# A change to a kernel

A Trainium2 kernel in Tile for eight cores. Each change is traced through the code before it is run; then its result is given, and at the end why.

## The inputs

From the reference program:

~~~python
kernel_name = 'mk_seq_preln_d1_jaxref_r4_bfd567'
~~~

The reference program's inputs, by name, type and shape, before any split over the cores:

~~~text
L0_attn_x: bfloat16 [2, 2048, 512]
L0_attn_CQ_w: bfloat16 [128, 512]
L0_attn_CQ_b: bfloat16 [128]
L0_attn_CQC_w: bfloat16 [0, 128]
L0_attn_CQC_b: bfloat16 [0]
L0_attn_CQR_w: bfloat16 [128, 512]
L0_attn_CQR_b: bfloat16 [128]
L0_attn_CKV_w: bfloat16 [128, 512]
L0_attn_CKV_b: bfloat16 [128]
L0_attn_CKR_w: bfloat16 [128, 512]
L0_attn_CKR_b: bfloat16 [128]
L0_attn_CKC_w: bfloat16 [0, 128]
L0_attn_CKC_b: bfloat16 [0]
L0_attn_CV_w: bfloat16 [128, 128]
L0_attn_CV_b: bfloat16 [128]
L0_attn_OUT_w: bfloat16 [512, 128]
L0_attn_OUT_b: bfloat16 [512]
L0_ffn_gate_w: bfloat16 [8, 512]
L0_ffn_w1: bfloat16 [8, 512, 352]
L0_ffn_w2: bfloat16 [8, 352, 512]
L0_ffn_w3: bfloat16 [8, 512, 352]
L0_ffn_sw1: bfloat16 [512, 352]
L0_ffn_sw2: bfloat16 [352, 512]
L0_ffn_sw3: bfloat16 [512, 352]
~~~

## The kernel

This version passes the check below. Parts that the changes do not touch are left out, as marked.

~~~python
import numpy as np
from contextlib import ExitStack
import concourse.bass as bass
from concourse import mybir
from concourse.masks import make_identity
F = mybir.dt.float32
B = mybir.dt.bfloat16
E = mybir.EngineType
A = mybir.ActivationFunctionType
ALU = mybir.AluOpType
AX = mybir.AxisListType
GROUP = [list(range(8))]
H = 352
HP = 384
CAP = 64
I32 = mybir.dt.int32
SHIFT = 296.0
BOUND2 = 350464.0
NORM2 = 900.0
FORCE = 0
def input_shard_spec():
    return {"L0_attn_x": ("core_a", ("core_b", "hbm"), None)}
def rope_tables():
    inv = 1.0 / 10000.0 ** (np.arange(0, 128, 2, dtype=np.float32) / np.float32(128))
    ang = np.arange(2048, dtype=np.float32)[None, :] * inv.astype(np.float32)[:, None]
    ang = np.concatenate([ang, ang], 0).astype(np.float64)
    sign = np.where(np.arange(128) < 64, -1.0, 1.0)[:, None]
    return np.stack([np.cos(ang), np.sin(ang) * sign], 1).astype(np.float32)
def kernel(tc, ins, outs):
# ... lines 30 to 36 left out
    SYNC = mybir.DependencyInfo(mybir.DependencyClass.Sync, mybir.DependencyReason.DATA)
    def after(later, earlier):
        tc.add_manual_dep(later.ins, earlier.ins.name, SYNC, reason="order")
    with ExitStack() as es:
        sb = es.enter_context(tc.sbuf_pool(name="sb", bufs=1))
        wk = es.enter_context(tc.sbuf_pool(name="wk", bufs=2))
        pS = es.enter_context(tc.psum_pool(name="pS", bufs=2))
        pA = es.enter_context(tc.psum_pool(name="pA", bufs=1))
        pH = es.enter_context(tc.psum_pool(name="pH", bufs=3))
        xs = sb.tile([128, 4, 512], B, name="xs")
        xv = g["x"][0].rearrange("(j p) d -> p j d", p=128)
        for j in (0, 2):
            nc.sync.dma_start(out=xs[:, j : j + 2, :], in_=xv[:, j : j + 2, :])
        wnat = sb.tile([128, 3, 512], B, name="wnat", tag="t_wnat")
        for i, n in enumerate(("CKR_w", "CQR_w", "CKV_w")):
            nc.sync.dma_start(out=wnat[:, i, :], in_=g[n][:, :])
        zer = sb.tile([128, 512], B, name="zer")
        nc.vector.memset(zer[:], 0.0)
        mhalf = sb.tile([128, 1], F, name="mhalf")
        nc.vector.memset(mhalf[:], -0.5)
        ones = sb.tile([1, 128], B, name="ones")
        nc.vector.memset(ones[:], 1.0)
        warm = sb.tile([128, 2], F, name="warm")
        nc.scalar.activation(warm[:, 0:1], mhalf[:], A.Gelu)
        ident = sb.tile([128, 128], B, name="ident")
        make_identity(nc, ident[:])
        cs = sb.tile([128, 2, 512], F, name="cs", tag="t_cs")
        nc.gpsimd.dma_start(out=cs[:], in_=tab[:, :].rearrange("p (t s) -> p t s", t=2)[:, :, bass.ds(sh0, 512)])
        rows = sb.tile([1, 1024], B, name="rows")
        for i, n in enumerate(("CKR_b", "CQR_b", "CKV_b", "CV_b")):
            nc.sync.dma_start(out=rows[:, 128 * i : 128 * i + 128], in_=g[n].rearrange("(o p) -> o p", o=1))
        cvn = sb.tile([128, 128], B, name="cvn")
        nc.sync.dma_start(out=cvn[:], in_=g["CV_w"][:, :])
        nc.sync.dma_start(out=rows[:, 512:1024], in_=g["OUT_b"].rearrange("(o p) -> o p", o=1))
        own = sb.tile([128, 4, 128], B, name="own")
        nc.sync.dma_start(out=own[:], in_=g["OUT_w"].rearrange("(k p) c -> p k c", p=128))
        gwn = sb.tile([8, 512], B, name="gwn")
        nc.sync.dma_start(out=gwn[:], in_=g["gate_w"][:, :])
        Va = sb.tile([128, 8, 4, 32], B, name="Va")
        QT = sb.tile([128, 8, 512], B, name="QT")
        KT = sb.tile([128, 8, 512], B, name="KT")
        nc.vector.memset(KT[:, 0:4], 0.0)
        nc.vector.memset(QT[:, 0:4], 0.0)
        def norm(src, dst):
            st = wk.tile([128, 6], F, name="st")
            mv = wk.tile([128, 2], F, name="mv")
            rs = wk.tile([128, 1], F, name="rs")
            nc.vector.bn_stats(st[:], src)
            nc.vector.bn_aggr(mv[:], st[:])
            nc.vector.tensor_scalar(rs[:], mv[:, 1:2], 1e-5, None, op0=ALU.add)
            p = nc.gpsimd.tensor_tensor(rs[:], rs[:], mhalf[:], op=ALU.pow)
            nc.vector.tensor_scalar(dst, src, mv[:, 0:1], rs[:], op0=ALU.subtract, op1=ALU.mult)
            return p
        def tr(n):
            return pH.tile([128, n, 128], B, name="tr", tag="h")
        dummy = pA.tile([128, 512], F, name="dummy", tag="acc")
        def keep_busy(n, rhs):
            for _ in range(n):
                nc.tensor.matmul(dummy[:], zer[:, 0:128], rhs, start=True, stop=True)
        keep_busy(10, zer[:])
        wT = sb.tile([128, 5, 4, 128], B, name="wT", tag="t_wT")
# ... lines 98 to 106 left out
        xnT = sb.tile([128, 4, 512], B, name="xnT", tag="t_xnT")
        for j in range(4):
            xn = wk.tile([128, 512], B, name="xn")
# ... lines 110 to 118 left out
        bp = pH.tile([128, 5], F, name="bp", tag="h")
# ... lines 120 to 124 left out
        bias = sb.tile([128, 5], F, name="bias")
        nc.scalar.copy(bias[:], bp[:])
        cvT = sb.tile([128, 128], B, name="cvT")
# ... lines 128 to 130 left out
        cvb = sb.tile([128, 128], F, name="cvb")
        t = pH.tile([128, 128], F, name="pcvb", tag="h")
        nc.tensor.matmul(t[:], ones[:], rows[:, 384:512], start=True, stop=True)
        nc.scalar.copy(cvb[:], t[:])
        def proj(pool, tag, i):
            p = pool.tile([128, 512], F, name="pp", tag=tag)
            for k in range(4):
                nc.tensor.matmul(p[:], wT[:, i, k], xnT[:, k], start=k == 0, stop=k == 3)
            return p
        hm = sb.tile([128, 8], B, name="hm")
# ... lines 141 to 143 left out
        qk = sb.tile([128, 2, 512], B, name="qk")
        gelus = []
        ckv = sb.tile([128, 512], B, name="ckv")
        for i in range(2):
            pp = proj(pS, "s", i)
            tt = wk.tile([128, 2, 512], F, name="tt", tag="big")
# ... lines 150 to 156 left out
        vs = sb.tile([128, 8, 4, 32], B, name="vs")
        nc.gpsimd.memset(vs[:, :, :, 16:32], 0.0)
        nc.gpsimd.memset(vs[:, :, :, 16:17], 1.0)
        pv = pH.tile([128, 4, 128], F, name="pv", tag="h")
# ... lines 161 to 165 left out
        sq = sb.tile([128, 2, 512], B, name="sq")
# ... lines 167 to 169 left out
        w1 = sb.tile([128, 9, 4, HP], B, name="w1")
        w3 = sb.tile([128, 9, 4, HP], B, name="w3")
        w2 = sb.tile([128, 9, 3, 512], B, name="w2")
# ... lines 173 to 188 left out
        tri = sb.tile([128, 128], B, name="tri")
        nc.gpsimd.memset(tri[:], 1.0)
        nc.gpsimd.affine_select(out=tri[:], in_=tri[:], pattern=[[1, 128]], compare_op=ALU.is_gt, fill=0.0, base=0, channel_multiplier=-1)
        causal = sb.tile([128, 128], B, name="causal")
        nc.gpsimd.tensor_tensor(causal[:], tri[:], ident[:], op=ALU.add)
        slot = sb.tile([128, 128], F, name="slot")
        nc.gpsimd.iota(slot[:], pattern=[[1, 128]], base=-128, channel_multiplier=0, allow_small_or_imprecise_dtypes=True)
        slotb = sb.tile([128, 128], B, name="slotb")
        nc.gpsimd.tensor_copy(slotb[:], slot[:])
        owT = sb.tile([128, 4, 128], B, name="owT")
        gT = sb.tile([128, 4, 8], B, name="gT")
        ob = sb.tile([128, 512], B, name="ob")
        identf = sb.tile([128, 128], F, name="identf")
# ... lines 202 to 204 left out
        ao = sb.tile([128, 4, 8, 16], B, name="ao")
        mx = sb.tile([128, 3], F, name="mx")
        fl = sb.tile([1, 8], F, name="fl")
        ints = sb.tile([1, 8], I32, name="ints")
        flg = sb.tile([128, 3], F, name="flg")
        allf = sb.tile([128, 8, 3], F, name="allf")
        CORE = [E.PE, E.Activation, E.DVE, E.Pool]
        tail_mask = sb.tile([128, 128], F, name="tail_mask")
        nc.gpsimd.memset(tail_mask[:], 0.0)
        nc.gpsimd.affine_select(out=tail_mask[:], in_=tail_mask[:], pattern=[[-1, 128]], compare_op=ALU.is_ge, fill=-3e38, base=0, channel_multiplier=1)
        def true_max():
            m = wk.tile([128, 32, 32], B, name="rowmax", tag="big")
            nc.vector.memset(m[:], 0.0)
            keep = wk.tile([128, 1], F, name="keep")
            nc.vector.memset(keep[:], 1.0)
            nc.gpsimd.affine_select(out=keep[:], in_=keep[:], pattern=[[0, 1]], compare_op=ALU.not_equal, fill=0.0, base=-16, channel_multiplier=1)
            nc.gpsimd.affine_select(out=keep[:], in_=keep[:], pattern=[[0, 1]], compare_op=ALU.not_equal, fill=0.0, base=-80, channel_multiplier=1)
            for b in range(2):
                for qt in range(16):
                    c = 16 * b + qt
                    nk = (qt + 1) * 128
                    part = wk.tile([128, 6], F, name="part")
                    q = Qv[64 * b : 64 * b + 16, qt // 4, qt % 4, :]
                    for n, k0 in enumerate(range(0, nk, 512)):
                        w = min(512, nk - k0)
                        p = pS.tile([128, 2, 512], F, name="s", tag="s")
                        nc.tensor.matmul(p[:, 0, 0:w], q, KT[64 * b : 64 * b + 16, k0 // 512, 0:w], start=True, stop=True)
                        if k0 + w == nk:
                            d = wk.tile([128, 128], F, name="diag")
                            nc.vector.tensor_tensor(d[:], p[:, 0, w - 128 : w], tail_mask[:], op=ALU.add)
                            nc.vector.tensor_reduce(part[:, 5:6], d[:], axis=AX.X, op=ALU.max)
                            w -= 128
                        if w:
                            nc.vector.tensor_reduce(part[:, n : n + 1], p[:, 0, 0:w], axis=AX.X, op=ALU.max)
                        else:
                            nc.vector.tensor_copy(part[:, n : n + 1], part[:, 5:6])
                    nn = -(-nk // 512)
                    nc.vector.tensor_copy(part[:, nn : nn + 1], part[:, 5:6])
                    nc.vector.tensor_reduce(m[:, c, 16:17], part[:, 0 : nn + 1], axis=AX.X, op=ALU.max, negate=True)
            for i in range(4):
                t = pH.tile([128, 4, 128], B, name="mT", tag="h")
                for b in range(2):
                    for q in range(4):
                        nc.tensor.transpose(t[64 * b : 64 * b + 32, q], m[:, 16 * b + 4 * i + q], ident[:])
                for r in (0, 64):
                    nc.vector.scalar_tensor_tensor(
                        QT[r : r + 32, i], QT[r : r + 32, i], keep[r : r + 32], t[r : r + 32].rearrange("p q f -> p (q f)"), op0=ALU.mult, op1=ALU.add)
        tasks = []
        class Task:
            def __init__(self, eng, cost, fn, deps=(), acq=(), rel=(), prio=0.0, mode="f"):
                self.eng, self.cost, self.fn, self.mode, self.prio = eng, cost, fn, mode, prio
                self.deps = [d for d in deps if d is not None]
                self.acq, self.rel, self.end, self.slots = acq, rel, None, {}
                tasks.append(self)
        T = Task
        def copier(cost, dst, src, deps, acq=(), rel=(), prio=0.0):
            t = T("AV", cost, None, deps, acq, rel, prio)
            t.fn = lambda: (nc.vector.tensor_copy if t.eng == "V" else nc.scalar.copy)(dst(), src())
            return t
        sizes = {"s": 2, "a": 1, "h": 3, "pt": 4, "xc": 2, "gs": 8, "gg": 4, "yb": 1, "sw": 2, "allr": 2}
        def emit_in_order():
            for t in tasks:
                if t.fn:
                    t.fn()
            tasks.clear()
        def emit_scheduled():
            rings = {k: [] for k in sizes}
            free = {"P": 0.0, "A": 0.0, "V": 0.0, "G": 0.0}
            mode = "f"
            left = list(enumerate(tasks))
            while left:
                cands = []
                for n, t in left:
                    if any(d.end is None for d in t.deps):
                        continue
                    start = 0.0
                    ok = True
                    for k in t.acq:
                        ring = rings[k]
                        if len(ring) >= sizes[k]:
                            r = ring[len(ring) - sizes[k]]
                            if r[0] is None:
                                ok = False
                                break
                            start = max(start, r[0] + 0.2)
                    if not ok:
                        continue
                    for e in ("A", "V") if t.eng == "AV" else (t.eng,):
                        at = start
                        for d in t.deps:
                            at = max(at, d.end + (0.0 if d.eng is None else 0.06 if d.eng == e == "P" else 0.13 if d.eng == e else 0.2 if d.eng == "P" else 0.17))
                        if e:
                            at = max(at, free[e])
                        cands.append((at, n, t, e))
                assert cands, [(t.eng, t.acq) for _, t in left[:20]]
                first = min(c[0] for c in cands)
                near = [c for c in cands if c[0] <= first + 0.02]
                start, n, t, e = min(near, key=lambda c: (c[2].prio, c[1]))
                if t.eng == "AV":
                    both = [c for c in cands if c[2] is t]
                    start, e = min((c[0] + t.cost[c[3] == "V"], c[3]) for c in both)
                    t.eng, t.cost = e, t.cost[e == "V"]
                    start -= t.cost
                cost = t.cost
                if t.eng == "P" and t.mode != mode:
                    cost += 0.1
                    mode = t.mode
                t.end = start + cost
                if t.eng:
                    free[t.eng] = t.end
                for k in t.acq:
                    slot = [None]
                    rings[k].append(slot)
                    t.slots[k] = slot
                for owner, k in t.rel:
                    owner.slots[k][0] = t.end
                if t.fn:
                    t.fn()
                left.remove((n, t))
            tasks.clear()
        start_of, here, su = {}, {}, []
        oTs = [wk.tile([128, 2, 128], B, name="oT", bufs=4) for _ in range(4)]
        def attention(j):
            fill = bool(here)
            pr = 10 * j + 5
            d = {}
            lo = lambda kt: max(0, -(-(kt - j) // 4))
            groups, kt = [], 0
            while kt < 13 + j:
                n = {4: 1, 3: 1, 2: 2, 1: 4}[4 - lo(kt)]
                groups.append(list(range(kt, min(kt + n, 13 + j))))
                kt += n
            def unit(g, kts):
                i0 = lo(kts[0])
                na = 4 - i0
                n = len(kts)
                def S():
                    st = d["s", g] = pS.tile([128, 2, 512], F, name="s", tag="s")
                    sv = st[:, :, 0 : n * na * 128].rearrange("p b (n f) -> p b n f", n=n)
                    if fill and j < 1:
                        w = 256 if j == 0 else 256
                        for b in range(2):
                            nc.tensor.matmul(st[:, b, 0:w], zer[64 * b : 64 * b + 64, 0:128], zer[64 * b : 64 * b + 64, 0:w], start=True, stop=True)
                    for q, kt in enumerate(kts):
                        for b in range(2):
                            nc.tensor.matmul(
                                sv[:, b, q], Kv[64 * b : 64 * b + 64, kt // 4, kt % 4, :], Qv[64 * b : 64 * b + 64, i0:4, j, :], start=True, stop=True)
                def X():
                    pt = d["p", g] = wk.tile([128, 2, n, na, 128], B, name="pt", bufs=4)
                    nc.scalar.activation(pt[:].rearrange("p b n a f -> p b (n a f)"), d["s", g][:, :, 0 : n * na * 128], A.Exp, scale=0.25)
                def M(q):
                    pt = d["p", g]
                    if fill:
                        nc.vector.tensor_tensor(pt[:, :, q, 0], pt[:, :, q, 0], causal[:, None, :].to_broadcast([128, 2, 128]), op=ALU.mult)
                        return
                    nc.gpsimd.affine_select(
                        out=pt[:, :, q, 0], in_=pt[:, :, q, 0], pattern=[[0, 2], [1, 128]], compare_op=ALU.is_ge, fill=0.0, base=0, channel_multiplier=-1)
                def V():
                    if g == 0:
                        d["a"] = pA.tile([128, 2, 128], F, name="acc", tag="acc")
# ... lines 365 to 388 left out
        Ar = sb.tile([128, 4, 8, 16], B, name="Ar")
        x1 = sb.tile([128, 4, 512], F, name="x1")
        xh = sb.tile([128, 4, 512], B, name="xh", tag="t_cs")
        xhT = sb.tile([128, 4, 4, 128], B, name="xhT", tag="t_wT")
        sel = sb.tile([128, 4, 8, CAP], B, name="sel", tag="t_xnT")
        swT = sb.tile([128, 4, 4, 128], B, name="swT", tag="t_wnat")
        res = sb.tile([128, 4, 512], B, name="res")
        allr = sb.tile([128, 2, 8, 512], B, name="allr")
        tps = sb.tile([128, 4, 8, 1], B, name="tps")
        cbs = sb.tile([128, 4, 8, 1], B, name="cbs")
        ov = sb.tile([128, 4, 8], F, name="ov")
        base = sb.tile([128, 5, 8], F, name="base")
        nc.gpsimd.memset(base[:, 0], 0.0)
        hot = sb.tile([128, 8], F, name="hot")
        hs_ = sb.tile([128, 4], F, name="hs_")
        flh = sb.tile([1, 8], F, name="flh")
        names = sb.tile([1, 8], F, name="names")
        nc.gpsimd.iota(names[:], pattern=[[1, 8]], base=0, channel_multiplier=0, allow_small_or_imprecise_dtypes=True)
        onesq = sb.tile([128, 128], B, name="onesq")
        nc.gpsimd.memset(onesq[:], 1.0)
        def setup(dep):
            d = {}
            def P1():
                d["o"] = pH.tile([128, 4, 128], B, name="tr", tag="h")
                for k in range(4):
                    nc.tensor.transpose(d["o"][:, k], own[:, k], ident[:])
            def P2():
                d["g"] = pH.tile([128, 4, 8], B, name="tg", tag="h")
                for k in range(4):
                    nc.tensor.transpose(d["g"][:, k], gwn[:, k * 128 : (k + 1) * 128], ident[0:8, 0:8])
            def P3():
                d["b"] = pH.tile([128, 512], F, name="pob", tag="h")
                nc.tensor.matmul(d["b"][:], ones[:], rows[:, 512:1024], start=True, stop=True)
# ... lines 422 to 426 left out
        def norms(dep):
            d = {}
            def P():
                nb = d["nb"] = pH.tile([128, 2, 8, 4], F, name="nb", tag="h")
                for i in range(2):
                    for j in range(4):
                        nc.tensor.matmul(nb[:, i, :, j], sq[:, i, j * 128 : j * 128 + 128], hm[:], start=True, stop=True)
            a = T("G", 2.2, lambda: nc.gpsimd.tensor_tensor(sq[:], qk[:], qk[:], op=ALU.mult), [dep], prio=90)
            p = T("P", 0.25, P, [a], ["h"], prio=90)
            return T("V", 0.25, lambda: nc.vector.tensor_reduce(flg[:, 0:2], d["nb"][:].rearrange("p i s j -> p i (s j)"), axis=AX.X, op=ALU.max), [p], rel=[(p, "h")], prio=90)
        def verdict(dep):
            d = {}
            def P():
                d["t"] = pH.tile([1, 3, 128], F, name="mt", tag="h")
                for i in range(3):
                    nc.tensor.transpose(d["t"][:, i], mx[:, i : i + 1], identf[:])
            def V1():
                nc.vector.tensor_reduce(fl[:, 0:3], d["t"][:], axis=AX.X, op=ALU.max)
            def V2():
                nc.vector.tensor_tensor(fl[:, 3:4], fl[:, 0:1], fl[:, 1:2], op=ALU.mult)
                nc.vector.tensor_scalar(fl[:, 4:6], fl[:, 0:2], NORM2, None, op0=ALU.is_gt)
            def V3():
                nc.vector.scalar_tensor_tensor(fl[:, 3:4], fl[:, 3:4], BOUND2, fl[:, 2:3], op0=ALU.is_gt, op1=ALU.max)
            def V4():
                nc.vector.tensor_reduce(fl[:, 0:1], fl[:, 3:6], axis=AX.X, op=ALU.max)
            t = T("V", 0.2, lambda: nc.vector.tensor_reduce(mx[:], allf[:].rearrange("p r f -> p f r"), axis=AX.X, op=ALU.max), [dep], prio=230)
# ... lines 453 to 457 left out
        def post(j, at_done, base_done=None, fresh=True):
            pr = 10 * j + 6
            d = {}
            def P1():
                d["o"] = pH.tile([128, 2, 2, 2, 32], B, name="ot", tag="h")
                for i in range(2):
                    nc.tensor.transpose(d["o"][:, i].rearrange("p b r c -> p (b r c)"), oTs[j][:, i], ident[:])
            def V1():
                o = d["o"]
                rd = wk.tile([128, 2, 2, 2, 1], F, name="rd")
                nc.vector.reciprocal(rd[:], o[:, :, :, :, 16:17])
                for b in range(2):
                    nc.vector.tensor_tensor(
                        ao[:, j, 4 * b : 4 * b + 4].rearrange("p (h r) c -> p h r c", h=2), o[:, :, b, :, 0:16],
                        rd[:, :, b].to_broadcast([128, 2, 2, 16]), op=ALU.mult)
            def G1():
                with tc.collective(replica_groups=GROUP, shared_outs=[Ar[:, j]], sems=1) as cc:
                    n = cc.remote_dma_broadcast_einops(Ar[:, j], ao[:, j], remote_sem=cc.sems[0], rearrange="R P S F -> S P R F")
                    cc.wait_inc(cc.sems[0], n, acquire=[Ar[:, j]])
            def P2():
                d["t"] = pH.tile([128, 1, 128], B, name="tr", tag="h")
                nc.tensor.transpose(d["t"][:, 0], Ar[:, j].rearrange("p r c -> p (r c)"), ident[:])
            def V2():
                d["at"] = wk.tile([128, 128], B, name="at")
                i = nc.vector.tensor_copy(d["at"][:], d["t"][:, 0])
                if fresh:
                    load_weights(i, *{0: (5, 6), 1: (7,)}.get(j, ()))
            def P3():
                d["p"] = pH.tile([128, 512], F, name="o", tag="h")
                nc.tensor.matmul(d["p"][:], d["at"][:], owT[:].rearrange("p k c -> p (k c)"), start=True, stop=True)
            def V3():
                nc.vector.tensor_add(x1[:, j], d["p"][:], x1[:, j])
                st = wk.tile([128, 6], F, name="st")
                mv = d["mv"] = wk.tile([128, 2], F, name="mv")
                rs = d["rs"] = wk.tile([128, 1], F, name="rs")
                nc.vector.bn_stats(st[:], x1[:, j])
                nc.vector.bn_aggr(mv[:], st[:])
                nc.vector.tensor_scalar(rs[:], mv[:, 1:2], 1e-5, None, op0=ALU.add)
            def G3():
                nc.gpsimd.tensor_tensor(d["rs"][:], d["rs"][:], mhalf[:], op=ALU.pow)
            def V4():
                nc.vector.tensor_scalar(xh[:, j], x1[:, j], d["mv"][:, 0:1], d["rs"][:], op0=ALU.subtract, op1=ALU.mult)
            def P4():
                d["t4"] = pH.tile([128, 4, 128], B, name="tr", tag="h")
                for k in range(4):
                    nc.tensor.transpose(d["t4"][:, k], xh[:, j, k * 128 : (k + 1) * 128], ident[:])
            def P5():
                d["lg"] = pH.tile([128, 8], F, name="lg", tag="h")
                for k in range(4):
                    nc.tensor.matmul(d["lg"][:], xhT[:, j, k], gT[:, k], start=k == 0, stop=k == 3)
            def A5():
                d["sg"] = wk.tile([128, 8], F, name="sg")
                nc.scalar.activation(d["sg"][:], d["lg"][:], A.Tanh, scale=0.5)
            def V5():
                l = wk.tile([128, 8], F, name="l")
                m8 = wk.tile([128, 8], F, name="m8")
                d["ms"] = wk.tile([128, 8], B, name="ms")
                nc.vector.tensor_copy(l[:], d["lg"][:])
                nc.vector.max(m8[:], l[:])
                nc.vector.tensor_scalar(d["ms"][:], l[:], m8[:, 1:2], None, op0=ALU.is_ge)
            def P6():
                d["ps"] = pH.tile([128, 2, 8], F, name="ps", tag="h")
                nc.tensor.matmul(d["ps"][:, 0], tri[:], d["ms"][:], start=True, stop=True)
                nc.tensor.matmul(d["ps"][:, 1], onesq[:], d["ms"][:], start=True, stop=True)
            def V6():
                tp = tps[:, j]
                nc.vector.scalar_tensor_tensor(tp[:, :, 0], d["ms"][:], -128.0, d["ps"][:, 0], op0=ALU.mult, op1=ALU.add)
                nc.vector.tensor_scalar(ov[:, j], d["ps"][:, 1], -float(CAP), 0.0, op0=ALU.add, op1=ALU.max)
                nc.vector.tensor_tensor(
                    sel[:, j], slotb[:, None, 0:CAP].to_broadcast([128, 8, CAP]), tp.to_broadcast([128, 8, CAP]), op=ALU.is_equal)
            def V7():
                sg = d["sg"]
                dn = wk.tile([128, 1], F, name="dn")
                nc.vector.scalar_tensor_tensor(sg[:], sg[:], 1.0, d["ms"][:], op0=ALU.add, op1=ALU.mult)
                nc.vector.tensor_reduce(dn[:], sg[:], axis=AX.X, op=ALU.add)
                nc.vector.tensor_scalar(dn[:], dn[:], 2e-20, 0.8, op0=ALU.add, op1=ALU.mult)
                nc.vector.reciprocal(dn[:], dn[:])
                nc.vector.tensor_scalar(cbs[:, j, :, 0], sg[:], dn[:], None, op0=ALU.mult)
            def G7():
                d["sw"] = wk.tile([128, 8, CAP], B, name="sw")
                nc.gpsimd.tensor_tensor(d["sw"][:], sel[:, j], cbs[:, j].to_broadcast([128, 8, CAP]), op=ALU.mult)
                nc.gpsimd.tensor_tensor(base[:, j + 1], base[:, j], ov[:, j], op=ALU.add)
            p1 = T("P", 0.13, P1, [at_done], ["h"], prio=pr)
# ... lines 541 to 550 left out
            p4 = T("P", 0.22, P4, [v4], ["h"], prio=pr)
            v4b = copier((0.48, 0.33), lambda: xhT[:, j], lambda: d["t4"][:], [p4], rel=[(p4, "h")], prio=pr)
            p5 = T("P", 0.1, P5, [v4b], ["h"], prio=pr)
            a5 = T("A", 0.06, A5, [p5], prio=pr)
            v5 = T("V", 0.54, V5, [p5, a5], rel=[(p5, "h")], prio=pr)
            p6 = T("P", 0.06, P6, [v5], ["h"], prio=pr)
            v6 = T("V", 0.81, V6, [p6], rel=[(p6, "h")], prio=pr)
            v7 = T("V", 0.94, V7, [v6, a5], prio=pr)
            g7 = T("G", 1.15, G7, [v7], ["sw"], prio=pr + 60)
            d.update(xhT=v4b, sel=v6, swd=g7, v7=v7)
            return d
        def routed(j, d, selv, y_extra, out, pr, wready=None, spare=False, deps=(), before=()):
            pool, tag, hk = (pS, "s", "s") if spare else (pH, "h", "h")
            r = {}
            def xc():
                if "xc" not in r:
                    r["xc"] = allr[:, 0, 0:4].rearrange("p k (e s) -> p k e s", e=8) if spare else wk.tile([128, 4, 8, CAP], B, name="xc", tag="big")
                return r["xc"]
            def ybt():
                if "yb" not in r:
                    r["yb"] = allr[:, 0, 4:8] if spare else wk.tile([128, 4, 512], B, name="yb", bufs=1)
                return r["yb"]
            sT = allr[:, 1, 0].rearrange("p (c t) -> p c t", c=4) if spare else swT[:, j]
            first = None
            gots = []
            def gather(k):
                def P():
                    r["gp", k] = pool.tile([128, 8, CAP], F, name="gp", tag=tag)
                    nc.tensor.matmul(r["gp", k][:].rearrange("p e s -> p (e s)"), xh[:, j, k * 128 : (k + 1) * 128], selv().rearrange("p e s -> p (e s)"), start=True, stop=True)
                p = T("P", 0.27, P, [d["sel"]] + list(deps), [hk] + (["xc"] if k == 0 else []), prio=pr)
                c = copier((0.48, 0.6), lambda: xc()[:, k], lambda: r["gp", k][:], [p], rel=[(p, hk)], prio=pr)
                return p, c
            for k in range(4):
                p, c = gather(k)
                first = first or p
                gots.append(c)
            def hidden(e):
                def P():
                    hu = r["hu", e] = pool.tile([128, 2, 3, CAP], F, name="hs", tag=tag)
                    for v, w in enumerate((w1, w3)):
                        for ht in range(3):
                            for k in range(4):
                                nc.tensor.matmul(hu[:, v, ht], w[:, e, k, ht * 128 : ht * 128 + 128], xc()[:, k, e], start=k == 0, stop=k == 3)
                def A1():
                    r["th", e] = allr[:, 1, 1, 0 : 3 * CAP].rearrange("p (t s) -> p t s", t=3) if spare else wk.tile([128, 3, CAP], B, name="ths")
                    nc.scalar.activation(r["th", e][:], r["hu", e][:, 0], A.Tanh, scale=0.5)
                def V1():
                    hu = r["hu", e]
                    gg = r["g", e] = allr[:, 1, 2 + e % 4, 0 : 3 * CAP].rearrange("p (t s) -> p t s", t=3) if spare else wk.tile([128, 3, CAP], B, name="gs", bufs=8)
                    nc.vector.scalar_tensor_tensor(gg[:], r["th", e][:], 1.0, hu[:, 0], op0=ALU.add, op1=ALU.mult)
                    nc.vector.tensor_tensor(gg[:], gg[:], hu[:, 1], op=ALU.mult)
                p = T("P", 0.8, P, gots + ([wready[e]] if wready and wready.get(e) else []), [hk] if spare else [hk, "gs"], prio=pr)
                a = T("A", 0.21, A1, [p], prio=pr)
                return p, T("V", 0.67, V1, [a], rel=[(p, hk)], prio=pr)
            parts = 2 if j == 3 and not spare else 1
            outs_ = [[] for _ in range(parts)]
            for c in range(4):
                pair = [hidden(2 * c), hidden(2 * c + 1)]
                if c == 1:
                    def PT():
                        r["t"] = pool.tile([128, 4, 128], B, name="tr", tag=tag)
                        for k in range(4):
                            nc.tensor.transpose(r["t"][:, k], d["sw"][:, 2 * k : 2 * k + 2].rearrange("p e s -> p (e s)"), ident[:])
                    pt_ = T("P", 0.26, PT, [d["swd"]], [hk], prio=pr)
                    ct = copier((0.48, 0.33), lambda: sT, lambda: r["t"][:], [pt_], rel=[(pt_, hk)] + ([(d["swd"], "sw")] if d["swd"].slots is not None and "sw" in d["swd"].acq else []), prio=pr)
                def down(lo, w, c=c, pair=pair):
                    def P():
                        ys = r["ys", c, lo] = pool.tile([128, w], F, name="ys", tag=tag)
                        for ht in range(3):
                            sz = 96 if ht == 2 else 128
                            for q in range(2):
                                nc.tensor.matmul(ys[64 * q : 64 * q + 64], r["g", 2 * c + q][0:sz, ht], w2[0:sz, 2 * c + q, ht, lo : lo + w], start=ht == 0, stop=ht == 2)
                    p = T("P", 0.8 * w / 512, P, [pair[0][1], pair[1][1]], [hk] + (["yb"] if c == 0 and lo == 0 and not spare else []),
                          rel=[] if spare or lo + w < 512 else [(pair[0][0], "gs"), (pair[1][0], "gs")], prio=pr + (lo > 0), mode="c")
                    return p, copier((0.27 + 0.21 * (w // 512), 0.33 + 0.27 * (w // 512)), lambda: ybt()[:, c, lo : lo + w], lambda: r["ys", c, lo][:], [p], rel=[(p, hk)], prio=pr)
# ... lines 626 to 630 left out
            def PY(lo, w):
                y = r["y", lo] = pool.tile([128, w], F, name="y", tag=tag)
                ex = y_extra()
                for n, (gg, q, ht) in enumerate(ex):
                    sz = 96 if ht == 2 else 128
                    nc.tensor.matmul(y[:], gg[0:sz, q], w2[0:sz, 8, ht, lo : lo + w], start=n == 0, stop=False)
                for c in range(4):
                    nc.tensor.matmul(y[:], sT[:, c], ybt()[:, c, lo : lo + w], start=c == 0 and not ex, stop=c == 3)
            extra_rel = d.get("gg_rel", []) if not spare else []
            ends, last = [], None
            for n in range(parts):
                w = 512 // parts
                py = last = T("P", 0.27 * (4 if spare else 7) / parts, (lambda lo=n * w: PY(lo, w)), outs_[n] + [ct, last] + (d.get("shared", []) if not spare else []) + list(before), [hk],
                              rel=([] if spare else [(firsty, "yb"), (first, "xc")]) + extra_rel if n == parts - 1 else [], prio=pr)
                ends.append(T("V", 0.62 / parts + (0.05 if parts > 1 else 0), (lambda lo=n * w: out(r["y", lo], lo, w)), [py], rel=[(py, hk)], prio=pr))
            return ends
        def moe(j, d, final, wready=None, before=()):
# ... lines 648 to 650 left out
            def half(hts):
                m = len(hts)
                r = {}
                def P():
                    hu = r["hu"] = pH.tile([128, 2, 2, 128], F, name="hu", tag="h")
                    for q, ht in enumerate(hts):
                        for v, w in enumerate((w1, w3)):
                            for k in range(4):
                                nc.tensor.matmul(hu[:, v, q], w[:, 8, k, ht * 128 : ht * 128 + 128], xhT[:, j, k], start=k == 0, stop=k == 3)
                def A1():
                    r["th"] = wk.tile([128, 2, 128], B, name="th")
                    nc.scalar.activation(r["th"][:, 0:m], r["hu"][:, 0, 0:m], A.Tanh, scale=0.5)
                def V1():
                    hu, th = r["hu"], r["th"]
                    gg = wk.tile([128, 2, 128], B, name="gg", bufs=4)
                    nc.vector.scalar_tensor_tensor(gg[:, 0:m], th[:, 0:m], 1.0, hu[:, 0, 0:m], op0=ALU.add, op1=ALU.mult)
                    nc.vector.scalar_tensor_tensor(gg[:, 0:m], gg[:, 0:m], 0.5, hu[:, 1, 0:m], op0=ALU.mult, op1=ALU.mult)
                    for q, ht in enumerate(hts):
                        sh.append((gg, q, ht))
                p = T("P", 0.55 * m, P, [d["xhT"]], ["h", "gg"], prio=pr)
                a = T("A", 0.06 + 0.1 * m, A1, [p], prio=pr)
                v = T("V", 0.27 + 0.265 * m, V1, [a], rel=[(p, "h")], prio=pr)
                d["shared"].append(v)
                d["gg_rel"].append((p, "gg"))
            half((0, 1))
            half((2,))
            return routed(j, d, lambda: sel[:, j], lambda: sh, lambda y, lo, w: final(j, y, lo, w), pr, wready, before=before)
        def spill(pd, norms_done):
            pr = 112
            r = {}
            g7 = pd[3]["swd"]
            u = wk.tile([128, 2, 4, 8], F, name="u8")
            v = wk.tile([128, 2, 4, 1], F, name="v8")
            hb = hot[:, None, :].to_broadcast([128, 4, 8])
            def V1():
                nc.vector.tensor_reduce(hs_[:, 0:1], base[:, 4], axis=AX.X, op=ALU.max)
                nc.vector.tensor_reduce(hs_[:, 1:2], base[:, 4], axis=AX.X, op=ALU.add)
            def V2():
                nc.vector.tensor_scalar(hot[:], base[:, 4], hs_[:, 0:1], None, op0=ALU.is_ge)
                nc.vector.tensor_scalar(hs_[:, 2:3], hs_[:, 1:2], hs_[:, 0:1], None, op0=ALU.is_gt)
                nc.vector.scalar_tensor_tensor(u[:, 0], tps[:, :, :, 0], -float(CAP), base[:, 0:4], op0=ALU.is_ge, op1=ALU.mult)
            def V4():
                nc.vector.scalar_tensor_tensor(hs_[:, 3:4], hs_[:, 0:1], 0.0, flg[:, 2:3], op0=ALU.is_gt, op1=ALU.is_gt)
            def G4():
                nc.gpsimd.tensor_tensor(hot[:], hot[:], hs_[:, 3:4].to_broadcast([128, 8]), op=ALU.mult)
                nc.gpsimd.tensor_tensor(flh[:], hot[0:1], names[:], op=ALU.mult)
                nc.gpsimd.tensor_tensor(u[:, 0], u[:, 0], tps[:, :, :, 0], op=ALU.add)
                nc.gpsimd.tensor_tensor(u[:, 0], u[:, 0], hb, op=ALU.mult)
                nc.gpsimd.tensor_tensor(u[:, 1], cbs[:, :, :, 0], hb, op=ALU.mult)
            def V5():
                nc.vector.tensor_reduce(hs_[0:1, 3:4], flh[:], axis=AX.X, op=ALU.add)
                nc.vector.tensor_reduce(v[:, :, :, 0], u[:], axis=AX.X, op=ALU.add)
                nc.vector.tensor_copy(ints[:, 2:3], hs_[0:1, 3:4])
                s2 = r["s2"] = wk.tile([128, 2, 4, CAP], B, name="s2", tag="pt", bufs=4)
                nc.vector.tensor_tensor(
                    s2[:, 0], slotb[:, None, 128 - CAP : 128].to_broadcast([128, 4, CAP]), v[:, 0].to_broadcast([128, 4, CAP]), op=ALU.is_equal)
            def G5():
                s2 = r["s2"]
                nc.gpsimd.tensor_tensor(s2[:, 1], s2[:, 0], v[:, 1].to_broadcast([128, 4, CAP]), op=ALU.mult)
                with tc.collective(replica_groups=GROUP, shared_outs=[allf[:]], sems=1) as cc:
                    n = cc.remote_dma_broadcast_einops(allf[:], flg[:], remote_sem=cc.sems[0], repeat="R p f -> S p R f")
                    cc.wait_inc(cc.sems[0], n, acquire=[allf[:]])
            def P6():
                r["e"] = nc.values_load(ints[0:1, 2:3], engines=[E.PE], min_val=0, max_val=7)
                gp = r["gp"] = pS.tile([128, 4, CAP], F, name="gp2", tag="s")
                for k in range(4):
                    for j in range(4):
                        nc.tensor.matmul(gp[:, k], xh[:, j, k * 128 : (k + 1) * 128], r["s2"][:, 0, j], start=j == 0, stop=j == 3)
            def V6():
                r["x2"] = wk.tile([128, 4, CAP], B, name="x2", tag="pt", bufs=4)
                nc.vector.tensor_copy(r["x2"][:], r["gp"][:])
            def P7():
                r["t2"] = pS.tile([CAP, 4, 128], B, name="t2", tag="s")
                for j in range(4):
                    nc.tensor.transpose(r["t2"][:, j], r["s2"][:, 1, j], ident[:])
            def A7():
                r["sT"] = wk.tile([CAP, 4, 128], B, name="sT", tag="pt", bufs=4)
                nc.scalar.copy(r["sT"][:], r["t2"][:])
            def P8(q):
                if q == 0:
                    r["hu"] = pS.tile([128, 2, 512], F, name="hu2", tag="s")
                for k in range(4):
                    nc.tensor.matmul(r["hu"][0:CAP, q, 0:H], r["x2"][:, k], (w1, w3)[q][:, bass.ds(r["e"], 1), k, 0:H].rearrange("p o h -> p (o h)"), start=k == 0, stop=k == 3)
            def A8():
                r["g2"] = wk.tile([CAP, 2, 512], B, name="g2", tag="pt", bufs=4)
                nc.scalar.activation(r["g2"][:, 1, 0:H], r["hu"][0:CAP, 0, 0:H], A.Tanh, scale=0.5)
            def V8():
                g2, hu = r["g2"], r["hu"]
                nc.vector.scalar_tensor_tensor(g2[:, 0, 0:H], g2[:, 1, 0:H], 1.0, hu[0:CAP, 0, 0:H], op0=ALU.add, op1=ALU.mult)
                nc.vector.tensor_tensor(g2[:, 0, 0:H], g2[:, 0, 0:H], hu[0:CAP, 1, 0:H], op=ALU.mult)
            def P9():
                r["t3"] = pS.tile([128, 3, CAP], B, name="t3", tag="s")
                for ht in range(3):
                    sz = 96 if ht == 2 else 128
                    nc.tensor.transpose(r["t3"][0:sz, ht], r["g2"][:, 0, ht * 128 : ht * 128 + sz], ident[0:CAP, 0:CAP])
            def A9():
                r["gT2"] = wk.tile([128, 3, CAP], B, name="gT2", tag="pt", bufs=4)
                nc.scalar.copy(r["gT2"][:, 0:2], r["t3"][:, 0:2])
                nc.scalar.copy(r["gT2"][0:96, 2], r["t3"][0:96, 2])
            def P10():
                r["y2"] = pS.tile([128, 512], F, name="y2", tag="s")
                for ht in range(3):
                    sz = 96 if ht == 2 else 128
                    nc.tensor.matmul(r["y2"][0:CAP], r["gT2"][0:sz, ht], w2[0:sz, bass.ds(r["e"], 1), ht].rearrange("p o d -> p (o d)"), start=ht == 0, stop=ht == 2)
            def A10():
                r["yb"] = wk.tile([CAP, 512], B, name="yb2", tag="pt", bufs=4)
                nc.scalar.copy(r["yb"][:], r["y2"][0:CAP])
            def P11(j):
                r["o", j] = pS.tile([128, 512], F, name="y3", tag="s")
                nc.tensor.matmul(r["o", j][:], r["sT"][:, j], r["yb"][:], start=True, stop=True)
            v1 = T("V", 0.15, V1, [g7], prio=pr)
            v2 = T("V", 0.45, V2, [v1], prio=pr)
            v3 = T("V", 0.1, lambda: nc.vector.scalar_tensor_tensor(flg[:, 2:3], hs_[:, 0:1], float(CAP), hs_[:, 2:3], op0=ALU.is_gt, op1=ALU.max), [v2], prio=pr)
# ... lines 764 to 787 left out
        def final(j, y, lo=0, w=512):
            adds[j] = adds.get(j, 0) + w
            nc.vector.tensor_add((res if adds[j] > 512 else x1)[:, j, lo : lo + w], y[:], x1[:, j, lo : lo + w])
        def send(j, store, parts=1):
            w = 512 // parts
            dst = [allr[:, j % 2, :, n * w : n * w + w] for n in range(parts)]
            with tc.collective(replica_groups=GROUP, shared_outs=dst, sems=parts) as cc:
                inc = [
                    cc.remote_dma_broadcast_einops(dst[n], res[:, j, n * w : n * w + w], remote_sem=cc.sems[n], repeat="R p f -> S p R f")
                    for n in range(parts)]
                for n in range(parts):
                    cc.wait_inc(cc.sems[n], inc[n], acquire=[dst[n]])
            for n in range(parts):
                store.dma_start(
                    out=out.rearrange("b (i j p) d -> j p (b i) d", j=4, p=128)[j, :, :, n * w : n * w + w], in_=dst[n])
        def base_row(j):
            nc.vector.tensor_tensor(x1[:, j], xs[:, j], ob[:], op=ALU.add)
        keep_busy(6, zer[:])
        with tc.manual_schedule(engines={E.PE, E.Activation, E.DVE, E.Pool, E.SP}):
# ... lines 807 to 817 left out
            def spread(x, i):
                def fn():
                    a, b = (KT[64:80, i], KT[0:16, 4 + i]) if x == "K" else (Qv[64:80, 0:4, i, :], Qv[0:16, 4:8, i, :])
                    c = nc.vector.tensor_copy(a, b)
                    if (x, i) == ("Q", 0):
                        load_weights(c, 2, 3, 4)
                here[x, i] = T("V", 0.25, fn, [arr[x]], prio=-1 if i == 0 else 1 + i)
# ... lines 825 to 828 left out
            for j in range(4):
# ... lines 830 to 833 left out
                if j == 0:
                    su[:] = setup(start_of["first"])
                b = T("V", 0.6, (lambda j=j: base_row(j)), [su[0]], prio=80 + j)
                pd[j] = post(j, done, b)
                wready.update({e: pd[j]["w"] for e in {0: (5, 6), 1: (7,)}.get(j, ())})
            for j in range(4):
                if j == 3:
# ... lines 841 to 845 left out
            for j in range(4):
                gs_ = T("G", 0.8, (lambda j=j: send(j, nc.sync, len(fin[j]))), fin[j] + [sp[j], prev, start_of["att"]], prio=200)
                prev = T(None, 3.2, None, [gs_])
            emit_scheduled()
            rare = nc.values_load(ints[0:1, 0:1], engines=CORE + [E.SP], min_val=0, max_val=1)
            with tc.If(rare > (0 if not FORCE else -1)):
                true_max()
                adds.clear()
                su.clear()
                for j in range(4):
                    base_row(j)
                    d = post(j, attention(j), fresh=False)
                    moe(j, d, final)
                    emit_in_order()
                    s2 = wk.tile([128, 8, CAP], B, name="sel2", tag="pt", bufs=4)
                    sw2 = wk.tile([128, 8, CAP], B, name="sw2", tag="pt", bufs=4)
# ... lines 862 to 864 left out
                    z = T(None, 0.0, None)
                    routed(j, {"sel": z, "swd": z, "sw": sw2}, lambda: s2[:], lambda: [], lambda y, lo, w: final(j, y, lo, w), 0, spare=True)
                    emit_in_order()
                    send(j, nc.scalar)
~~~

## The check

Each version is built for the chip and then run in the instruction-level simulator with its race detector on. The run must end, and the outputs must be finite and agree with the reference within bounds. A version can fail by a data race, a semaphore race, a deadlock, NaN or inf, wrong values, a read of memory that it has not written, or a refusal by the build. The simulator fills memory that was never written with NaN and refuses most reads of bytes that still belong to an earlier tile. Tile gives a tile its slot at its first write; tiles of one tag take their slots in the order in which the code first writes them, while other ready work may be reordered; a deadlock over slots is found when the kernel is built.

## Change 1, to the kernel above

~~~diff
--- before.py
+++ after.py
@@ -1,3 +1,4 @@
+import re
 import numpy as np
 from contextlib import ExitStack
 import concourse.bass as bass
@@ -17,7 +18,26 @@
 SHIFT = 296.0
 BOUND2 = 350464.0
 NORM2 = 900.0
-FORCE = 0
+ORDER = """
+3 4 11 46 12 5 15 13 18 14 16 7 21 19 17 9 24 22 20 6 28 25 23 29 31 32 35 36 26 27 V47 33 30 73 37 34 76 105
+74 38 80 48 V39 77 81 75 83 53 78 86 8 79 84 43 82 89 10 54 85 55 87 93 50 90 161 96 94 97 91 88 92 100 V49
+95 98 101 126 52 A51 102 99 57 129 58 103 V104 60 127 132 128 130 133 61 131 62 136 44 106 137 134 107 139
+140 142 63 135 138 143 45 141 64 145 146 V65 108 149 66 150 147 220 67 241 152 68 242 144 243 148 156 69 153
+110 151 182 157 111 154 113 70 183 185 155 158 159 188 186 A160 114 244 162 189 163 191 184 115 245 192 116
+187 190 195 246 117 198 247 V118 196 199 193 119 201 249 164 194 197 204 120 202 71 A250 121 V248 208 205 72
+200 166 122 251 203 209 167 A252 206 123 169 211 170 215 212 253 216 A254 291 213 207 292 210 217 214 171 218
+269 172 173 293 V174 A219 A270 221 222 175 255 176 177 178 258 256 259 257 266 179 267 223 260 268 263 264
+261 225 265 226 A262 297 228 124 A298 271 229 273 230 276 274 275 231 A272 281 277 232 282 125 278 A233 283
+180 279 234 A280 235 236 284 285 286 294 295 237 181 296 287 319 238 V320 A288 301 V302 299 289 239 290 A300
+240 303 391 341 392 A304 393 305 342 343 308 306 309 307 313 394 314 316 310 317 323 315 324 311 395 318 325
+321 A312 369 326 396 A322 V370 327 331 332 397 334 328 333 335 347 399 349 A348 336 401 400 353 A350 450 V354
+430 A451 403 V431 402 404 432 405 337 329 V433 A338 351 344 406 A330 345 407 V352 346 339 340 358 363 359 360
+364 408 355 366 365 409 373 356 357 384 367 410 412 374 385 368 376 377 375 386 381 378 420 382 421 383 422
+361 480 387 413 A362 A388 379 487 371 A380 428 A372 414 V429 423 426 424 V427 389 425 481 437 390 482 438 415
+434 439 444 435 436 456 447 445 457 446 448 458 483 466 459 467 449 468 469 489 460 416 418 461 470 471 417
+440 454 462 A441 A455 A463 419 484 452 491 A453 474 472 A475 464 V473 442 476 A465 V443 477 478 485 479 493
+486
+"""
 def input_shard_spec():
     return {"L0_attn_x": ("core_a", ("core_b", "hbm"), None)}
 def rope_tables():
@@ -261,66 +281,17 @@
             t = T("AV", cost, None, deps, acq, rel, prio)
             t.fn = lambda: (nc.vector.tensor_copy if t.eng == "V" else nc.scalar.copy)(dst(), src())
             return t
-        sizes = {"s": 2, "a": 1, "h": 3, "pt": 4, "xc": 2, "gs": 8, "gg": 4, "yb": 1, "sw": 2, "allr": 2}
         def emit_in_order():
             for t in tasks:
                 if t.fn:
                     t.fn()
             tasks.clear()
         def emit_scheduled():
-            rings = {k: [] for k in sizes}
-            free = {"P": 0.0, "A": 0.0, "V": 0.0, "G": 0.0}
-            mode = "f"
-            left = list(enumerate(tasks))
-            while left:
-                cands = []
-                for n, t in left:
-                    if any(d.end is None for d in t.deps):
-                        continue
-                    start = 0.0
-                    ok = True
-                    for k in t.acq:
-                        ring = rings[k]
-                        if len(ring) >= sizes[k]:
-                            r = ring[len(ring) - sizes[k]]
-                            if r[0] is None:
-                                ok = False
-                                break
-                            start = max(start, r[0] + 0.2)
-                    if not ok:
-                        continue
-                    for e in ("A", "V") if t.eng == "AV" else (t.eng,):
-                        at = start
-                        for d in t.deps:
-                            at = max(at, d.end + (0.0 if d.eng is None else 0.06 if d.eng == e == "P" else 0.13 if d.eng == e else 0.2 if d.eng == "P" else 0.17))
-                        if e:
-                            at = max(at, free[e])
-                        cands.append((at, n, t, e))
-                assert cands, [(t.eng, t.acq) for _, t in left[:20]]
-                first = min(c[0] for c in cands)
-                near = [c for c in cands if c[0] <= first + 0.02]
-                start, n, t, e = min(near, key=lambda c: (c[2].prio, c[1]))
-                if t.eng == "AV":
-                    both = [c for c in cands if c[2] is t]
-                    start, e = min((c[0] + t.cost[c[3] == "V"], c[3]) for c in both)
-                    t.eng, t.cost = e, t.cost[e == "V"]
-                    start -= t.cost
-                cost = t.cost
-                if t.eng == "P" and t.mode != mode:
-                    cost += 0.1
-                    mode = t.mode
-                t.end = start + cost
-                if t.eng:
-                    free[t.eng] = t.end
-                for k in t.acq:
-                    slot = [None]
-                    rings[k].append(slot)
-                    t.slots[k] = slot
-                for owner, k in t.rel:
-                    owner.slots[k][0] = t.end
+            for e, n in re.findall(r"([AV]?)(\d+)", ORDER):
+                t = tasks[int(n)]
+                t.eng = e or t.eng
                 if t.fn:
                     t.fn()
-                left.remove((n, t))
             tasks.clear()
         start_of, here, su = {}, {}, []
         oTs = [wk.tile([128, 2, 128], B, name="oT", bufs=4) for _ in range(4)]
@@ -556,7 +527,8 @@
             p6 = T("P", 0.06, P6, [v5], ["h"], prio=pr)
             v6 = T("V", 0.81, V6, [p6], rel=[(p6, "h")], prio=pr)
             v7 = T("V", 0.94, V7, [v6, a5], prio=pr)
-            g7 = T("G", 1.15, G7, [v7], ["sw"], prio=pr + 60)
+            g7 = T("G", 1.15, G7, [v7, start_of.get("g7") if j else None], ["sw"], prio=pr + 60)
+            start_of["g7"] = g7
             d.update(xhT=v4b, sel=v6, swd=g7, v7=v7)
             return d
         def routed(j, d, selv, y_extra, out, pr, wready=None, spare=False, deps=(), before=()):
@@ -592,7 +564,7 @@
                             for k in range(4):
                                 nc.tensor.matmul(hu[:, v, ht], w[:, e, k, ht * 128 : ht * 128 + 128], xc()[:, k, e], start=k == 0, stop=k == 3)
                 def A1():
-                    r["th", e] = allr[:, 1, 1, 0 : 3 * CAP].rearrange("p (t s) -> p t s", t=3) if spare else wk.tile([128, 3, CAP], B, name="ths")
+                    r["th", e] = allr[:, 1, 1, 0 : 3 * CAP].rearrange("p (t s) -> p t s", t=3) if spare else wk.tile([128, 3, CAP], B, name="ths", bufs=3)
                     nc.scalar.activation(r["th", e][:], r["hu", e][:, 0], A.Tanh, scale=0.5)
                 def V1():
                     hu = r["hu", e]
@@ -658,7 +630,7 @@
                             for k in range(4):
                                 nc.tensor.matmul(hu[:, v, q], w[:, 8, k, ht * 128 : ht * 128 + 128], xhT[:, j, k], start=k == 0, stop=k == 3)
                 def A1():
-                    r["th"] = wk.tile([128, 2, 128], B, name="th")
+                    r["th"] = wk.tile([128, 2, 128], B, name="th", bufs=3)
                     nc.scalar.activation(r["th"][:, 0:m], r["hu"][:, 0, 0:m], A.Tanh, scale=0.5)
                 def V1():
                     hu, th = r["hu"], r["th"]
@@ -848,7 +820,7 @@
                 prev = T(None, 3.2, None, [gs_])
             emit_scheduled()
             rare = nc.values_load(ints[0:1, 0:1], engines=CORE + [E.SP], min_val=0, max_val=1)
-            with tc.If(rare > (0 if not FORCE else -1)):
+            with tc.If(rare > 0):
                 true_max()
                 adds.clear()
                 su.clear()
~~~

### Trace

1. Hunks in order.
 - `import re` and the string `ORDER`: a fixed emission order of task numbers, with A or V for engine-free copies.
 - `FORCE = 0` is deleted; its last hunk writes `tc.If(rare > 0)`.
 - `sizes` and the list scheduler are deleted. The new loop does `t = tasks[int(n)]; t.eng = e or t.eng; t.fn()`. It touches these rings: pS "s" (2 slots), pA "acc" (1), pH "h" (3), pt (4), big (2), gs (8), gg (4), yb (1), sw (2).
 - `g7` gains a dependency on the previous g7, through `start_of["g7"]`.
 - `ths` and `th` go from 2 to 3 buffers.

2. Small hunks. `rare > (0 if not FORCE else -1)` with FORCE 0 is `rare > 0`, so nothing changes. `ths` is 3·64·2 = 384 bytes and `th` is 512 bytes, so growth is 896 bytes per partition, which is small. `Task` filters None from `deps`, so j = 0 builds; `slots` still exists for the test in `routed`.

3. Numbering. `deps` are no longer enforced, so ORDER must respect them itself. By the group loop, attention 0 has 8 groups: S11 X12 M13 V14, then 15–17, and so on to 35–38, with copy 39. Attention 1 is 73–104, attention 2 is 126–160, attention 3 is 182–219. The letters on 39, 104, 160 and 219 agree. The post blocks start at 53, 106, 162 and 221, with v4b at 65, 118, 174, 233 and g7 at 72, 125, 181, 240. The moe blocks start at 241, 291, 341 and 420, spill at 391, verdict at 480, and sends are 487, 489, 491, 493.

4. Is a task with a body omitted? Absent numbers include 0–2, 40–42, 56, 59, 109, 112, 165, 168, 224, 227, 398, 411, 488, 490, 492. They match positions of latency or weight-ready tasks with engine None and no body (488, 490, 492 are printed as `T(None, 3.2, None, ...)`). The lines creating 0–2, 40–42 and 411 are left out. Each derived copier number carries a letter, so none falls to a wrong engine string.

5. Does `base_row` read `ob` before it is written? 105 (j = 1) precedes 48 and 50, and 52 precedes A51. Its dependency is `su[0]`, and V47 precedes 105, 161, 52 and 220. If `su[0]` is the ob copy, 46/47 are that pair and the order holds. Setup's task lines are left out; the printed `[su[0]]` for `base_row`, which reads only `xs` and `ob`, supports it. owT and gT are ready by V49 and A51, before 60 and 66.

6. Spreads. 3–10 are K/Q spreads. K1 = 5 precedes S24 (kt 4), K2 = 7 precedes S31 (kt 7, 8), K3 = 9 precedes S35, Q1 = 6 precedes S73, and 8 and 10 precede attentions 2 and 3. Closed.

7. pS ring: it is enough that S of group n+2 follows X of group n. First: 11, 15, then 18 after X12. Middle: 129 after X101, 156 after X150's predecessor and X150. Last: 215 after X209. Spill: 399, 401, 403 after 400, 407 after 402, 409 after 406, 412 after 408, 418 after 415. The pt ring: X25 after V14, X146 after V135, X216 after V203. acc: V75 after V39, V128 after V104, V184 after A160. All hold.

8. pH, 3 slots: it is enough that each acquisition follows the release three back: then PE does not wait on a reader emitted behind it. Beginning: 46, 48, 53, then 50 after V47, 57 after V49, 60 after 54, 44 after A51, 106 after 58, 64 after 61, 66 after 45, 241 after 107. Middle: 301 after 238, 299 after A288, 289 after V320, 303 after V302, 341 after A300, 305 after 290; 450 after A348, 430 after A350, 432 after V354, 337 after A451. End: 423 after A380, 426 after A372, 389 after V429, 481 after 425, 437 after V427, 434 after 390, 444 after 482; 464 after A453, 442 after A475, 476 after V473, 478 after A465. No slot is reused ahead of its reader in program order.

9. MoE buffers. gs, in order of V1: moe 1's 307 follows down 261; moe 2's 357 takes 315's slot after 321; moe 3's 439 takes 360's after 361. yb, one buffer: A312 follows PY289, A362 follows PY339, A441 follows PY389. xc in big: A348 follows moe 0's last hidden 284, V431 follows moe 1's last hidden 334. sw: 181 follows PT269, 240 follows PT319. `ths` with three: 264 reuses 256's slot after 257. gg: 343 follows 289, 422 follows 339. Closed.

10. PY476 stands before V443; is yb unfinished? Columns 0:256 come from A441, A453, A463, V473, all before 476. Columns 256:512 come from V443, A455, A465, A475, all before 478. The order is right.

11. `base` chain: g7 appears as 72, 125, 181, 240, so `base[:, j + 1]` always reads a written row; 391 comes after 240. P6 at 399 loads `ints[0:1, 2:3]` after V5 at 396.

12. `final`: the second addition writes `res`. Row 3 has 419 first (512, into x1), then 477 and 479 reach 768 and 1024 and write both halves of `res`; 493 follows. 487 follows 290 and 413, 489 follows 340 and 415, 491 follows 390 and 417. Is 486 after 493 a fault? 480–486 fit the seven-step verdict, and `rare` is loaded after the loop. 480 follows the allf collective at 397.

13. Collectives on Pool run 55, 108, 164, 223, 397, 487, 489, 491, 493, the same on every core, and each follows its inputs. With deps behind each task in one total order, no cross-engine cycle forms. Semaphores still come from Tile and `cc.wait_inc`, untouched.

14. Weighing: no fault was found; the remaining doubt is in left-out task lists (setup, the None tasks). The riskiest access is `base_row` reading `ob` at 105, closed by `[su[0]]` with V47 earlier in ORDER; next is the h ring, closed link by link. The forecast is a pass.

Verdict before the run: it passes the check (chance of passing: 90 in 100).

### Result

The version passed the check.

## Why change 1 passed

A near version read memory that it had not written, or went out of bounds:

~~~text
concourse.bass_interp.WorkerFailure: Worker process crashed during simulation: 1 (exit code 1), 2 (exit code 1), 3 (exit code 1), 4 (exit code 1), 5 (exit code 1), 6 (exit code 1), 7 (exit code 1), 8 (exit code 1)
Worker 1 raised RuntimeError: Attempt to read data for sbuf tensor base_395 (id: 82) accessed memory that's uninitialized
(The other workers' errors are in this exception's `raised`, and on stderr.)
~~~

From that version to this one (the hunks that bear on the fault; 2 others are left out):

~~~diff
--- before.py
+++ after.py
@@ -20,22 +20,22 @@
 NORM2 = 900.0
 ORDER = """
-3 4 11 12 15 13 5 50 7 16 46 18 14 V47 V51 21 17 19 24 20 9 22 25 6 8 28 43 23 26 31 29 161 105 35 32 27 36
-30 73 33 34 37 76 38 V39 74 44 80 77 81 53 83 78 54 75 84 79 86 55 82 52 89 87 93 85 90 88 96 91 94 45 48 V49
-97 100 98 220 92 101 95 57 126 127 99 129 130 102 103 58 60 V104 132 106 136 133 61 128 131 134 137 107 139
-140 142 135 138 62 145 108 141 63 143 146 10 144 64 V65 149 152 66 241 150 156 147 67 68 110 153 69 148 242
-154 157 151 111 182 243 155 113 158 70 159 183 114 185 A160 115 244 162 186 245 188 189 191 163 192 249 184
-246 187 164 116 190 195 117 251 198 196 199 V250 247 193 V118 119 V252 201 194 V248 120 121 197 71 202 204
-208 166 205 209 122 167 200 123 203 169 211 215 170 212 72 216 269 206 213 291 253 207 217 210 214 292 A270
-218 171 172 A254 293 A219 173 A174 221 124 175 258 222 176 255 259 177 256 223 178 260 257 263 264 179 125
-266 261 265 267 268 225 A262 226 228 229 271 273 230 274 276 275 A272 277 281 231 282 278 232 A233 279 283
-234 284 235 V280 236 301 285 A302 319 286 V320 237 294 238 287 295 296 297 239 A288 299 289 V300 A298 180 240
-303 391 290 341 A304 323 392 305 342 393 394 324 343 325 306 308 395 313 309 314 307 310 315 316 311 317 326
-318 334 A312 327 335 396 331 328 336 397 332 321 333 329 337 V322 A330 349 351 399 V338 400 353 A350 428 A352
-347 A354 401 A429 339 A348 355 356 340 363 366 181 364 357 423 403 365 367 424 368 344 345 480 402 425 358
-346 359 373 405 404 374 360 361 375 371 406 369 V372 A362 A370 407 376 377 408 426 378 381 382 409 384 V427
-385 383 386 420 410 412 421 422 481 387 482 379 430 V388 414 413 A380 V431 415 432 389 V433 487 390 450 437
-434 438 V451 444 489 483 439 435 447 445 436 448 446 449 456 459 457 466 460 458 461 469 467 468 416 470 471
-417 418 491 454 462 442 484 A455 V443 472 A463 419 452 A473 440 485 A453 464 486 474 A441 V465 476 V475 477
-478 479 493
+3 4 11 46 12 5 15 13 18 14 16 7 21 19 17 9 24 22 20 6 28 25 23 29 31 32 35 36 26 27 V47 33 30 73 37 34 76 105
+74 38 80 48 V39 77 81 75 83 53 78 86 8 79 84 43 82 89 10 54 85 55 87 93 50 90 161 96 94 97 91 88 92 100 V49
+95 98 101 126 52 A51 102 99 57 129 58 103 V104 60 127 132 128 130 133 61 131 62 136 44 106 137 134 107 139
+140 142 63 135 138 143 45 141 64 145 146 V65 108 149 66 150 147 220 67 241 152 68 242 144 243 148 156 69 153
+110 151 182 157 111 154 113 70 183 185 155 158 159 188 186 A160 114 244 162 189 163 191 184 115 245 192 116
+187 190 195 246 117 198 247 V118 196 199 193 119 201 249 164 194 197 204 120 202 71 A250 121 V248 208 205 72
+200 166 122 251 203 209 167 A252 206 123 169 211 170 215 212 253 216 A254 291 213 207 292 210 217 214 171 218
+269 172 173 293 V174 A219 A270 221 222 175 255 176 177 178 258 256 259 257 266 179 267 223 260 268 263 264
+261 225 265 226 A262 297 228 124 A298 271 229 273 230 276 274 275 231 A272 281 277 232 282 125 278 A233 283
+180 279 234 A280 235 236 284 285 286 294 295 237 181 296 287 319 238 V320 A288 301 V302 299 289 239 290 A300
+240 303 391 341 392 A304 393 305 342 343 308 306 309 307 313 394 314 316 310 317 323 315 324 311 395 318 325
+321 A312 369 326 396 A322 V370 327 331 332 397 334 328 333 335 347 399 349 A348 336 401 400 353 A350 450 V354
+430 A451 403 V431 402 404 432 405 337 329 V433 A338 351 344 406 A330 345 407 V352 346 339 340 358 363 359 360
+364 408 355 366 365 409 373 356 357 384 367 410 412 374 385 368 376 377 375 386 381 378 420 382 421 383 422
+361 480 387 413 A362 A388 379 487 371 A380 428 A372 414 V429 423 426 424 V427 389 425 481 437 390 482 438 415
+434 439 444 435 436 456 447 445 457 446 448 458 483 466 459 467 449 468 469 489 460 416 418 461 470 471 417
+440 454 462 A441 A455 A463 419 484 452 491 A453 474 472 A475 464 V473 442 476 A465 V443 477 478 485 479 493
+486
 """
 def input_shard_spec():
@@ -528,5 +528,6 @@
             v6 = T("V", 0.81, V6, [p6], rel=[(p6, "h")], prio=pr)
             v7 = T("V", 0.94, V7, [v6, a5], prio=pr)
-            g7 = T("G", 1.15, G7, [v7], ["sw"], prio=pr + 60)
+            g7 = T("G", 1.15, G7, [v7, start_of.get("g7") if j else None], ["sw"], prio=pr + 60)
+            start_of["g7"] = g7
             d.update(xhT=v4b, sel=v6, swd=g7, v7=v7)
             return d
~~~

The weakest point is the running sum in `G7`, `base[:, j + 1], base[:, j], ov[:, j]`: each call reads the row that the previous call writes, and only row 0 is set, by `nc.gpsimd.memset(base[:, 0], 0.0)`. The new loop calls `t.fn()` in ORDER's sequence and reads no `deps`. The rule comes from the code and the message: a row must be written by an earlier emitted task, since tracking follows emission order and a writer emitted later cannot feed an earlier reader.

The `g7` tasks are 72, 125, 181 and 240 for j = 0 to 3. The passing ORDER has `282 125`, `237 181 296`, then `240 303 391`, with 72 earlier, so each row exists when it is read.

The near ORDER has `A298 180 240` and only later `366 181 364`. Task 240 then reads `base[:, 3]` before 181 has written it. The message names `base_395` and uninitialized memory but not the instruction. By the code, 240 is the first reader of an unwritten row: 391 reads row 4, which 240 writes, and 392, which also reads row 3, uses what 391 produces.

The added dependency `start_of.get("g7") if j else None` states this edge, but the replay loop never tests it; the changed ORDER is what keeps the rows in sequence. What the near version would do on a chip: not run.

The trace in hindsight. The forecast was right. Step 11 decided it: it lists 72, 125, 181, 240 in that order, which is the ordering that the near version lacks, and places 391 after 240, which the near version also does. Step 14 ranked `base_row` reading `ob` as riskiest; the near run failed on `base` instead. Step 4 (bodiless tasks) and step 5 (`su[0]` as the ob copy) rested on left-out lines. The pass is consistent with both, since a read of unwritten `ob` at 105 would have been refused.

To carry over. When a dependency-checked scheduler is replaced by a fixed emission order, check that loop-carried buffers such as `base` are emitted writer before reader, because a `deps` entry that the replay loop never reads protects nothing.
